# Ordering of the layer-1 combine writes into the two-slot `u` buffer on the vector engine

A Trainium2 kernel in raw Bass, reviewed for correctness before it was run.

## The reference

~~~python
import numpy as np
import jax
import jax.numpy as jnp
def _softmax(x, axis=-1):
    return jax.nn.softmax(x, axis=axis)
def _gelu(x):
    return jax.nn.gelu(x, approximate=True)
def _silu(x):
    return jax.nn.silu(x)
def _sigmoid(x):
    return jax.nn.sigmoid(x)
def _layernorm(x, axis=-1, eps=1e-05):
    m = jnp.mean(x, axis=axis, keepdims=True)
    v = jnp.var(x, axis=axis, keepdims=True)
    return (x - m) / jnp.sqrt(v + eps)
def _scatter_add(tgt, idx, src, axis=0):
    return tgt.at[idx].add(src)
def _segment_sum(src, seg, n):
    return jax.ops.segment_sum(src, seg, n)
kernel_name = 'mk_cond_resid_d1_seqx_r2_4b7b71'
def setup_inputs(seed: int=0):
    np.random.seed(seed)
    _w = jnp.asarray
    def _rec_inputs():
        import jax
        import jax.numpy as jnp
        _rk = jax.random.key(seed)
        x = -0.000125 + 0.9999 * jax.random.normal(jax.random.fold_in(_rk, 1), (16, 512, 512), jnp.float32)
        _lenS = 512 - jax.random.randint(jax.random.fold_in(_rk, 7), (16,), 0, max(1, 512 // 4) + 1, jnp.int32)
        _lenS2 = 512 - jax.random.randint(jax.random.fold_in(_rk, 8), (16,), 0, max(1, 512 // 4) + 1, jnp.int32)
        itok_B_0_7 = jax.random.randint(jax.random.fold_in(_rk, 11), (16,), 0, 8, jnp.int32)
        return (x, itok_B_0_7)
    x, itok_B_0_7 = _rec_inputs()
    def _L0_cond_setup():
        import jax, jax.numpy as jnp
        import numpy as np
        IN, HID, OUT, PART, E = (512, 2048, 512, 128, 8)
        B, N = (16, 1024)
        key = jax.random.key(seed)
        ks = jax.random.split(key, 8)
        s1 = 1.0 / np.sqrt(IN)
        s2 = 1.0 / np.sqrt(HID)
        return {'x': jax.random.normal(ks[0], (B, N, IN), dtype=jnp.float32), 'indices': jax.random.randint(ks[1], (B,), 0, E, dtype=jnp.int64), 'W1': jax.random.uniform(ks[2], (IN, HID), jnp.float32, -s1, s1), 'b1': jax.random.uniform(ks[3], (HID,), jnp.float32, -s1, s1), 'W2': jax.random.uniform(ks[4], (HID, OUT - PART), jnp.float32, -s2, s2), 'b2': jax.random.uniform(ks[5], (OUT - PART,), jnp.float32, -s2, s2), 'We': jax.random.uniform(ks[6], (E, HID, PART), jnp.float32, -s2, s2), 'be': jax.random.uniform(ks[7], (E, PART), jnp.float32, -s2, s2)}
    _L0_cond_all = _L0_cond_setup()
    _L0_cond_in = {k: v for k, v in _L0_cond_all.items() if k in ('W1', 'b1', 'W2', 'b2', 'We', 'be')}
    del _L0_cond_all
    return {'x': x, 'itok_B_0_7': itok_B_0_7, 'L0_cond_W1': _L0_cond_in['W1'], 'L0_cond_b1': _L0_cond_in['b1'], 'L0_cond_W2': _L0_cond_in['W2'], 'L0_cond_b2': _L0_cond_in['b2'], 'L0_cond_We': _L0_cond_in['We'], 'L0_cond_be': _L0_cond_in['be']}
def reference(x, itok_B_0_7, L0_cond_W1, L0_cond_b1, L0_cond_W2, L0_cond_b2, L0_cond_We, L0_cond_be):
    import jax
    import jax.numpy as jnp
    def _L0_cond_ref(x, indices, W1, b1, W2, b2, We, be):
        import jax, jax.numpy as jnp
        import numpy as np
        IN, HID, OUT, PART, E = (512, 2048, 512, 128, 8)
        B, N = (16, 1024)
        h = jax.nn.gelu(jnp.einsum('bni,ih->bnh', x, W1) + b1, approximate=False)
        shared_x = jnp.einsum('bnh,ho->bno', h, W2) + b2
        We_sel = We[indices]
        be_sel = be[indices]
        expert_x = jnp.einsum('bnh,bhp->bnp', h, We_sel) + be_sel[:, None, :]
        return jnp.concatenate([shared_x, expert_x], axis=-1)
    x = x + _L0_cond_ref(x, itok_B_0_7, L0_cond_W1, L0_cond_b1, L0_cond_W2, L0_cond_b2, L0_cond_We, L0_cond_be)
    return x
_drawn_inputs = setup_inputs
def setup_inputs(seed=0):
    import zlib
    import numpy as np
    out = dict(_drawn_inputs(seed))
    spreads = {}
    factors = {'L0_cond_b1': 6.363, 'L0_cond_b2': 4.872, 'L0_cond_be': 8.0}
    for name, (base, spread) in spreads.items():
        noise = np.random.default_rng([zlib.crc32(name.encode()), seed]).standard_normal(out[name].shape)
        drawn = base * np.exp(spread * noise) if base else spread * noise
        out[name] = jnp.asarray(drawn.astype(out[name].dtype))
    for name, factor in factors.items():
        out[name] = (out[name] * factor).astype(out[name].dtype)
    return out
~~~

## The kernel before

This version failed with a data race:

~~~text
RaceCondition: Single-core race (core 0)
WRITE(u) without proper synchronization with prior op READ(u) which is DVE instruction #62, but this WRITE is only synchronized with DVE instructions through #61.
Prior Instruction I-1328 : DVE TensorScalarPtr wait:S[h_hi_done]>=1 out=[dt.float16@h_ring_set+2048:[[16384, 128], [1, 2048]]] in=[dt.float32@u_set:[[4096, 128], [1, 2048]], dt.float32@scale_set+1:[[4, 128], [1, 1]], dt.float16@h_ring_set:[[16384, 128], [1, 2048]]] op0=AluOpType.mult reverse0=False op1=AluOpType.subtract reverse1=False apply_transpose=False is_tensor_scalar_addr=False is_scalar_tensor_tensor=True is_tensor_tensor_scan=False negate_second_output=False  update:S[h_lo_done]++1
Current Instruction I-1335 : DVE TensorTensor wait:S[l1_done]>=16 out=[dt.float32@u_set:[[4096, 128], [512, 2], [1, 256]]] in=[dt.float32@banks_set+512:[[2048, 128], [1, 512]], dt.float32@kept_set:[[1536, 128], [1, 512]]] op=AluOpType.add  update:S[c11_added]++1
~~~

~~~python
from contextlib import ExitStack
import concourse.bass as bass
from concourse import mybir
P = 128
B, N, IN, HID, OUT = 16, 512, 512, 2048, 512
PART, E = 128, 8
SHARED = OUT - PART
NH = N // 2
KC = IN // P
KH = KC // 2
HT = HID // P
OT = OUT // P
ST = SHARED // P
D = 4
C = HT // D
OPS = 7
BLOCK = KH * 2 * P
LAG = 2
WARM, WARM_MORE = 32, 14
F32 = mybir.dt.float32
F16 = mybir.dt.float16
I32 = mybir.dt.int32
BF16 = mybir.dt.bfloat16
ALU = mybir.AluOpType
ACT = mybir.ActivationFunctionType
AX = mybir.AxisListType
P1, P2, P6, P5, P7, P4, P3 = range(OPS)
W_OP = {P1: 0, P2: 1, P6: 4, P5: 3, P7: 5, P4: 2, P3: 6}
T_OF = {P6: 0, P5: 1, P7: 2, P4: 3}
T_READY = {P5: 1, P6: 2, P7: 3, P4: 4}
S_READY = {P5: 1, P6: 2, P7: 3, P3: 4}
BANK_A, BANK_B, BANK_C = range(3)
BANK = {P1: BANK_A, P2: BANK_B, P6: BANK_A, P5: BANK_C, P7: BANK_A, P4: BANK_A, P3: BANK_C}
OPENS = (P1, P2, P5)
UNITS = (2, 2, 3, 2, 2, 3, 2)
W2_READY = (1, 3, 4, 2)
EXP_MASK = 0x7F800000
EXP_MIN = float(27 << 23)
TOP_SUMS, TOP = 12, 14
def build(nc, x, idx, w1, w2, we, b1, b2, be, out):
    with ExitStack() as ctx:
        def sb(name, shape, dt):
            return ctx.enter_context(nc.sbuf_tensor(name, shape, dt))
        def sem(name):
            return ctx.enter_context(nc.semaphore(name))
        w1_hi = sb("w1_hi", [P, D, OPS, KH, 2, P], F16)
        w1_lo = sb("w1_lo", [P, D, OPS, KH, 2, P], F16)
        w2_hi = sb("w2_hi", [P, D, C, SHARED], F16)
        w2_lo = sb("w2_lo", [P, D, C, SHARED], F16)
        e_hi = sb("e_hi", [P, D, C, PART], F16)
        e_lo = sb("e_lo", [P, D, C, PART], F16)
        e_raw = sb("e_raw", [P, D, C * PART], F32)
        w2_stage = sb("w2_stage", [P, 2, C * SHARED], F32)
        x_raw = sb("x_raw", [P, 2, KC, N], F32)
        x_hi = sb("x_hi", [P, OPS, KH, NH], F16)
        x_lo = sb("x_lo", [P, OPS, KH, NH], F16)
        t_sum = sb("t_sum", [P, 4, KH, NH], F32)
        u = sb("u", [P, 2, C, N], F32)
        kept = sb("kept", [P, 3, 2, NH], F32)
        h_ring = sb("h_ring", [P, D, 2, C * N], F16)
        b1_sb = sb("b1_sb", [P, HT], F32)
        b2_sb = sb("b2_sb", [P, ST], F32)
        be_sb = sb("be_sb", [P, 2], F32)
        ones = sb("ones", [P, N], BF16)
        gelu_warm = sb("gelu_warm", [P, 1], F32)
        w_max = sb("w_max", [P, 2 * D + 1], BF16)
        first_x_max = sb("first_x_max", [P, KC], BF16)
        x_max = sb("x_max", [P, 2], BF16)
        e_max = sb("e_max", [P, 1], BF16)
        h_slope = sb("h_slope", [P, 1], F32)
        h_base = sb("h_base", [P, 1], F32)
        w1_top_all = sb("w1_top_all", [P, 1], F32)
        exps = sb("exps", [P, 2], I32)
        w_exps = sb("w_exps", [P, 1], I32)
        e_exps = sb("e_exps", [P, 1], I32)
        first_top = sb("first_top", [P, 1], F32)
        w2_top_all = sb("w2_top_all", [P, 1], F32)
        w1_scale = sb("w1_scale", [P, D], F32)
        w1_inv = sb("w1_inv", [P, D], F32)
        w2_scale = sb("w2_scale", [P, 1], F32)
        e_scale = sb("e_scale", [P, 1], F32)
        out_inv = sb("out_inv", [P, 2], F32)
        scale = sb("scale", [P, 2, 2], F32)
        inv = sb("inv", [P, 2, 2], F32)
        undo1 = sb("undo1", [P, 2, D], F32)
        undo2 = sb("undo2", [P, 2, 2], F32)
        banks = ctx.enter_context(nc.psum_tensor("banks", [P, 4, 2, NH], F32))
        out_ps = ctx.enter_context(nc.psum_tensor("out_ps", [P, OT, N], F32))
        tops = banks[:, 3, 0]
        w1_tops, w2_tops, first_x_tops = tops[:, 0:D], tops[:, D:2 * D], tops[:, 2 * D:2 * D + KC]
        x_tops, e_tops = tops[:, 12:14], tops[:, 14:15]
        x_loaded = [sem("x_loaded_even"), sem("x_loaded_odd")]
        first_x_loaded = [sem(f"first_x_loaded{k}") for k in range(KC)]
        w1_loaded = [sem(f"w1_loaded{d}") for d in range(D)]
        w2_loaded = [sem(f"w2_loaded{d}") for d in range(D)]
        e_loaded = sem("e_loaded")
        b1_loaded = sem("b1_loaded")
        b2_loaded = sem("b2_loaded")
        out_stored = [sem(f"out_stored{o}") for o in range(OT)]
        ones_set = sem("ones_set")
        first_x_max_done = sem("first_x_max_done")
        first_x_all_done = sem("first_x_all_done")
        x_max_read = sem("x_max_read")
        x_max_done = sem("x_max_done")
        x_all_done = sem("x_all_done")
        w1_max_done = sem("w1_max_done")
        w1_all_done = sem("w1_all_done")
        w2_max_done = sem("w2_max_done")
        w2_all_done = sem("w2_all_done")
        e_max_done = sem("e_max_done")
        e_all_done = sem("e_all_done")
        first_step = sem("first_step")
        first_h_scaled = sem("first_h_scaled")
        x_step = sem("x_step")
        e_step = sem("e_step")
        x_scaled = sem("x_scaled")
        w1_scaled = sem("w1_scaled")
        w2_scaled = sem("w2_scaled")
        e_scaled = sem("e_scaled")
        t_added = sem("t_added")
        s_added = sem("s_added")
        x_hi_done = sem("x_hi_done")
        x_lo_done = sem("x_lo_done")
        w1_hi_done = sem("w1_hi_done")
        w1_lo_done = sem("w1_lo_done")
        first_w1_hi = sem("first_w1_hi")
        first_w1_lo = sem("first_w1_lo")
        w2_hi_done = sem("w2_hi_done")
        w2_lo_done = sem("w2_lo_done")
        e_hi_done = sem("e_hi_done")
        e_lo_done = sem("e_lo_done")
        h_hi_done = sem("h_hi_done")
        h_lo_done = sem("h_lo_done")
        l1_done = sem("l1_done")
        l2_done = sem("l2_done")
        copies_done = sem("copies_done")
        c11_added = sem("c11_added")
        c22_added = sem("c22_added")
        c12_added = sem("c12_added")
        c21_read = sem("c21_read")
        gelu_done = sem("gelu_done")
        residual_done = sem("residual_done")
        out_summed = sem("out_summed")
        out_ready = sem("out_ready")
        def h_slot(d):
            return h_ring[:, d].rearrange("p a n -> p (a n)").bitcast(F32)
        def w1_raw(d):
            if d == 2:
                return x_raw[:, 1].rearrange("p k n -> p (k n)")
            if d == 3:
                return t_sum[:, :, :, :].rearrange("p a k n -> p (a k n)")
            return h_slot(2 - d)
        def s_sum(d):
            return u[:, 1].rearrange("p c n -> p (c n)") if d == 1 else h_slot({0: 3, 2: 0, 3: 3}[d])
        def w2_raw(d):
            return w2_stage[:, d] if d < 2 else h_slot({2: 2, 3: 1}[d])[:, :C * SHARED]
        def x_block(par, kh, nh):
            return x_raw[:, par, KH * kh:KH * (kh + 1), NH * nh:NH * (nh + 1)]
        def x_operand(par, i):
            if i in T_OF:
                return t_sum[:, T_OF[i]]
            return {P1: x_block(par, 0, 0), P2: x_block(par, 1, 0), P3: x_block(par, 1, 1)}[i]
        def w_operand(d, i):
            k = W_OP[i]
            if k < 3:
                return w1_raw(d)[:, (k + 1) * BLOCK:(k + 2) * BLOCK]
            return s_sum(d)[:, (k - 3) * BLOCK:(k - 2) * BLOCK]
        def flat(t, d, a, n):
            return t[:, d, a:a + n].rearrange("p a k j c -> p (a k j c)")
        def group_free(engine, b, d):
            if d < D - 1:
                engine.wait_ge(l2_done, (D - 1) * b + d + 1)
            else:
                engine.wait_ge(out_summed, OT * b + OT)
        block = ctx.enter_context(nc.Block())
        @block.sync
        def _(sp):
            def load_x(b, par, k):
                sp.dma_start(x_raw[:, par, k], x[bass.ds(b, 1), :, k].rearrange("a p n -> (a p) n")
                             ).then_inc(x_loaded[par], 16)
            def load_w1(d):
                sp.dma_start(w1_raw(d), w1[d]).then_inc(w1_loaded[d], 16)
            def load_w2(d):
                sp.dma_start(w2_raw(d), w2[d]).then_inc(w2_loaded[d], 16)
            def load_expert(b, par, after=None):
                e = sp.value_load(idx[0:1, bass.ds(b, 1)], min_val=0, max_val=E - 1)
                if after is not None:
                    sp.wait_ge(e_lo_done, after)
                sp.dma_start(e_raw[:, :, :].rearrange("p d n -> p (d n)"),
                             we[bass.ds(e, 1)].rearrange("a p n -> (a p) n")).then_inc(e_loaded, 16)
                sp.dma_start(be_sb[:, par:par + 1],
                             be[bass.ds(e, 1)].rearrange("a p n -> (a p) n")).then_inc(e_loaded, 16)
            def store(b, par, o):
                sp.wait_ge(out_ready, OT * b + o + 1)
                sp.dma_start(out[bass.ds(b, 1), o].rearrange("a p n -> (a p) n"),
                             x_raw[:, par, o]).then_inc(out_stored[o], 16)
            def reload_x(b, par, k):
                sp.wait_ge(out_stored[k], 16 * (b - 1))
                load_x(b, par, k)
            for k in range(KC):
                sp.dma_start(x_raw[:, 0, k], x[0, :, k]).then_inc(first_x_loaded[k], 16)
            load_w1(0)
            load_w1(1)
            sp.dma_start(b1_sb[:, :], b1).then_inc(b1_loaded, 16)
            load_w1(2)
            load_w2(0)
            load_w2(1)
            load_expert(0, 0)
            sp.dma_start(b2_sb[:, :], b2).then_inc(b2_loaded, 16)
            sp.wait_ge(x_lo_done, OPS)
            load_w1(3)
            sp.wait_ge(first_w1_lo, OPS)
            load_w2(2)
            sp.wait_ge(w1_lo_done, 2)
            load_w2(3)
            sp.wait_ge(w1_lo_done, 4)
            for k in range(KC):
                load_x(1, 1, k)
            load_expert(1, 1, D)
            with sp.Fori(0, B // 2 - 1) as pair:
                for par in (0, 1):
                    b = 2 * pair + par
                    store(b, par, 0)
                    store(b, par, 1)
                    reload_x(b + 2, par, 0)
                    store(b, par, 2)
                    reload_x(b + 2, par, 1)
                    store(b, par, 3)
                    reload_x(b + 2, par, 2)
                    reload_x(b + 2, par, 3)
                    load_expert(b + 2, par, D * b + 2 * D)
            for b in (B - 2, B - 1):
                for o in range(OT):
                    store(b, b % 2, o)
            for o in range(OT):
                sp.wait_ge(out_stored[o], 16 * B)
        @block.gpsimd
        def _(pool):
            def subtract(to, a, b):
                return nc.gpsimd.tensor_tensor(to, a, b, ALU.subtract)
            def add_s(d, part):
                a21, a11, a12, a22 = (w1_raw(d)[:, k * BLOCK:(k + 1) * BLOCK] for k in range(4))
                s1, s2, s3, s4 = (s_sum(d)[:, k * BLOCK:(k + 1) * BLOCK] for k in range(4))
                if part == 0:
                    pool.wait_ge(w1_loaded[d], 16)
                    nc.gpsimd.tensor_tensor(s1, a21, a22, ALU.add).then_inc(s_added, 1)
                    pool.wait_ge(s_added, 4 * d + 1)
                    subtract(s2, s1, a11).then_inc(s_added, 1)
                elif part == 1:
                    subtract(s3, a11, a21).then_inc(s_added, 1)
                else:
                    pool.wait_ge(s_added, 4 * d + 3)
                    subtract(s4, a12, s2).then_inc(s_added, 1)
            def add_t(b, par, part):
                b11, b12, b21, b22 = (x_block(par, k, n) for k in (0, 1) for n in (0, 1))
                if part == 0:
                    subtract(t_sum[:, 1], b12, b11).then_inc(t_added, 1)
                    pool.wait_ge(t_added, 4 * b + 1)
                    if b == 0:
                        for k in (KH, KH + 1):
                            pool.wait_ge(first_x_loaded[k], 16)
                    subtract(t_sum[:, 0], b22, t_sum[:, 1]).then_inc(t_added, 1)
                elif part == 1:
                    subtract(t_sum[:, 2], b22, b12).then_inc(t_added, 1)
                else:
                    pool.wait_ge(t_added, 4 * b + 3)
                    subtract(t_sum[:, 3], b21, t_sum[:, 0]).then_inc(t_added, 1)
            for k in range(KH):
                pool.wait_ge(first_x_loaded[k], 16)
            for part in range(3):
                add_t(0, 0, part)
                add_s(0, part)
            for d in range(1, D):
                if d == D - 1:
                    pool.wait_ge(first_w1_lo, OPS)
                for part in range(3):
                    add_s(d, part)
            pool.wait_ge(w1_lo_done, 2 * D - 2)
            for b in range(1, B):
                pool.wait_ge(x_loaded[b % 2], 64 * ((b + 1) // 2))
                pool.wait_ge(x_lo_done, OPS * b)
                for part in range(3):
                    add_t(b, b % 2, part)
        @block.scalar
        def _(act):
            def x_split(b, par, i):
                if i in T_OF:
                    act.wait_ge(t_added, 4 * b + T_READY[i])
                if not (isinstance(b, int) and b == 0):
                    act.wait_ge(l1_done, OPS * (D * b - 1) + i + 1)
                act.wait_ge(x_scaled, b + 1)
                nc.scalar.activation(x_hi[:, i], x_operand(par, i), ACT.Copy,
                                     scale=scale[:, par, 0:1]).then_inc(x_hi_done, 1)
            def first_w1_split(i):
                act.wait_ge(w1_scaled, 1)
                if i in S_READY:
                    act.wait_ge(s_added, S_READY[i])
                nc.scalar.activation(flat(w1_hi, 0, W_OP[i], 1), w_operand(0, i), ACT.Copy,
                                     scale=w1_scale[:, 0:1]).then_inc(first_w1_hi, 1)
            def w1_split(d, sums):
                act.wait_ge(w1_scaled, d + 1)
                if sums:
                    act.wait_ge(s_added, 4 * d + 4)
                    nc.scalar.activation(flat(w1_hi, d, 3, 4), s_sum(d), ACT.Copy,
                                         scale=w1_scale[:, d:d + 1]).then_inc(w1_hi_done, 1)
                else:
                    nc.scalar.activation(flat(w1_hi, d, 0, 3), w1_raw(d)[:, BLOCK:], ACT.Copy,
                                         scale=w1_scale[:, d:d + 1]).then_inc(w1_hi_done, 1)
            def first_h_split(d):
                act.wait_ge(first_h_scaled, 1)
                act.wait_ge(gelu_done, d + 1)
                if d == 0:
                    act.wait_ge(w1_lo_done, 4)
                else:
                    act.wait_ge(w2_lo_done, 2)
                nc.scalar.activation(h_ring[:, d, 0], u[:, d].rearrange("p c n -> p (c n)"), ACT.Copy,
                                     scale=scale[:, 0, 1:2]).then_inc(h_hi_done, 1)
            def w2_split(d):
                act.wait_ge(w2_scaled, 1)
                nc.scalar.activation(w2_hi[:, d].rearrange("p c n -> p (c n)"), w2_raw(d), ACT.Copy,
                                     scale=w2_scale[:, :]).then_inc(w2_hi_done, 1)
            def e_split(b, d):
                act.wait_ge(e_scaled, b + 1)
                if not (isinstance(b, int) and b == 0):
                    group_free(act, b - 1, d)
                nc.scalar.activation(e_hi[:, d].rearrange("p c n -> p (c n)"), e_raw[:, d], ACT.Copy,
                                     scale=e_scale[:, :]).then_inc(e_hi_done, 1)
            def residual(b, par):
                act.wait_ge(x_lo_done, OPS * (b + 1))
                act.wait_ge(e_loaded, 32 * (b + 1))
                for o in range(OT):
                    bias = b2_sb[:, o:o + 1] if o < ST else be_sb[:, par:par + 1]
                    done = nc.scalar.activation(x_raw[:, par, o], x_raw[:, par, o], ACT.Identity, bias=bias)
                done.then_inc(residual_done, 1)
            def keep(b, d, k):
                s = D * b + d
                first = isinstance(b, int) and s == 0
                act.wait_ge(l1_done, OPS * s + 2 * k + 1)
                if not first:
                    act.wait_ge((c11_added, c12_added, c22_added)[k], s)
                nc.scalar.activation(kept[:, k], banks[:, BANK_A], ACT.Copy).then_inc(copies_done, 1)
            def gelus(b, par, d):
                s = D * b + d
                un, to = undo1[:, par, d:d + 1], u[:, d % 2]
                act.wait_ge(c22_added, s + 1)
                for j in range(2):
                    t = to[:, 2 + j, NH:]
                    nc.scalar.activation(t, t, ACT.Gelu, scale=un, bias=b1_sb[:, C * d + 2 + j:C * d + 3 + j])
                act.wait_ge(l1_done, OPS * s + P4 + 1)
                if not (isinstance(b, int) and s < 2):
                    act.wait_ge(h_lo_done, s - 1)
                for j in range(2):
                    done = nc.scalar.activation(to[:, 2 + j, :NH], banks[:, BANK_A, j], ACT.Gelu, scale=un,
                                                bias=b1_sb[:, C * d + 2 + j:C * d + 3 + j])
                done.then_inc(c21_read, 1)
                act.wait_ge(c12_added, s + 1)
                for j in range(2):
                    done = nc.scalar.activation(to[:, j], to[:, j], ACT.Gelu, scale=un,
                                                bias=b1_sb[:, C * d + j:C * d + j + 1])
                done.then_inc(gelu_done, 1)
            def batch(b, par, last=False):
                keep(b, 0, 0)
                keep(b, 0, 1)
                keep(b, 0, 2)
                gelus(b, par, 0)
                keep(b, 1, 0)
                e_split(b, 0)
                keep(b, 1, 1)
                e_split(b, 1)
                keep(b, 1, 2)
                gelus(b, par, 1)
                residual(b, par)
                keep(b, 2, 0)
                keep(b, 2, 1)
                e_split(b, 2)
                keep(b, 2, 2)
                gelus(b, par, 2)
                closing(b, par, last)
            def closing(b, par, last):
                keep(b, 3, 0)
                if not last:
                    x_split(b + 1, 1 - par, P1)
                    x_split(b + 1, 1 - par, P2)
                keep(b, 3, 1)
                e_split(b, 3)
                keep(b, 3, 2)
                if not last:
                    x_split(b + 1, 1 - par, P6)
                    x_split(b + 1, 1 - par, P5)
                gelus(b, par, 3)
                if not last:
                    for i in (P7, P4, P3):
                        x_split(b + 1, 1 - par, i)
            act.wait_ge(ones_set, 1)
            nc.scalar.activation(gelu_warm[:, :], ones[:, 0:1], ACT.Gelu)
            for i in (P1, P2, P6, P5):
                x_split(0, 0, i)
            for i in (P1, P2, P6, P5):
                first_w1_split(i)
            keep(0, 0, 0)
            for i in (P7, P4):
                x_split(0, 0, i)
                first_w1_split(i)
            keep(0, 0, 1)
            x_split(0, 0, P3)
            first_w1_split(P3)
            keep(0, 0, 2)
            w1_split(1, False)
            w1_split(1, True)
            act.wait_ge(b1_loaded, 16)
            gelus(0, 0, 0)
            keep(0, 1, 0)
            keep(0, 1, 1)
            w1_split(2, False)
            keep(0, 1, 2)
            w1_split(2, True)
            gelus(0, 0, 1)
            first_h_split(0)
            keep(0, 2, 0)
            keep(0, 2, 1)
            keep(0, 2, 2)
            gelus(0, 0, 2)
            w2_split(0)
            e_split(0, 0)
            w2_split(3)
            first_h_split(1)
            w1_split(3, False)
            w1_split(3, True)
            w2_split(1)
            e_split(0, 1)
            w2_split(2)
            act.wait_ge(b2_loaded, 16)
            residual(0, 0)
            e_split(0, 2)
            closing(0, 0, False)
            with act.Fori(0, B // 2 - 1) as pair:
                batch(2 * pair + 1, 1)
                batch(2 * pair + 2, 0)
            batch(B - 1, 1, last=True)
        @block.vector
        def _(dve):
            def top(to, of):
                return nc.vector.tensor_reduce(to, of, AX.X, ALU.max, apply_absolute_value=True)
            def power(of, e, to_inv, to_scale, high, step, base):
                nc.vector.tensor_scalar(e, of.bitcast(I32), EXP_MASK, None, ALU.bitwise_and).then_inc(step, 1)
                dve.wait_ge(step, base + 1)
                nc.vector.tensor_scalar(to_inv.bitcast(I32), e, EXP_MIN, -float(high << 23), ALU.max, ALU.add
                                        ).then_inc(step, 1)
                dve.wait_ge(step, base + 2)
                return nc.vector.tensor_scalar(to_scale.bitcast(I32), to_inv.bitcast(I32), -1.0, float(254 << 23),
                                               ALU.mult, ALU.add)
            def split_lo(to, of, s, hi):
                return nc.vector.scalar_tensor_tensor(to, of, s, hi, ALU.mult, ALU.subtract)
            def first_x_top(k):
                dve.wait_ge(first_x_loaded[k], 16)
                top(first_x_max[:, k:k + 1], x_raw[:, 0, k]).then_inc(first_x_max_done, 1)
            def h_top(b):
                return nc.vector.tensor_scalar(x_max[:, 1:2], x_max[:, 0:1], h_slope[:, :], h_base[:, :], ALU.mult, ALU.add
                                               ).then_inc(x_max_done, 1)
            def x_top(b, par, loads):
                dve.wait_ge(x_loaded[par], 64 * loads)
                top(x_max[:, 0:1], x_raw[:, par].rearrange("p k n -> p (k n)")).then_inc(x_max_read, 1)
                dve.wait_ge(x_max_read, b)
                h_top(b)
            def e_top(b):
                dve.wait_ge(e_loaded, 32 * (b + 1))
                top(e_max[:, :], e_raw[:, :, :].rearrange("p d n -> p (d n)")).then_inc(e_max_done, 1)
            def w1_top(d):
                dve.wait_ge(w1_loaded[d], 16)
                top(w_max[:, d:d + 1], w1_raw(d)).then_inc(w1_max_done, 1)
            def w2_top(d):
                dve.wait_ge(w2_loaded[d], 16)
                top(w_max[:, D + d:D + d + 1], w2_raw(d)).then_inc(w2_max_done, 1)
            def x_scales(b, par):
                base = 2 * b - 2
                dve.wait_ge(x_all_done, b + 1)
                nc.vector.tensor_scalar(exps[:, :], x_tops.bitcast(I32), EXP_MASK, None, ALU.bitwise_and
                                        ).then_inc(x_step, 1)
                dve.wait_ge(x_step, base + 1)
                for k, high in enumerate((TOP_SUMS, TOP)):
                    done = nc.vector.tensor_scalar(inv[:, par, k:k + 1].bitcast(I32), exps[:, k:k + 1], EXP_MIN,
                                                   -float(high << 23), ALU.max, ALU.add)
                done.then_inc(x_step, 1)
                dve.wait_ge(x_step, base + 2)
                nc.vector.tensor_scalar(scale[:, par].bitcast(I32), inv[:, par].bitcast(I32), -1.0, float(254 << 23),
                                        ALU.mult, ALU.add)
                nc.vector.tensor_scalar(undo1[:, par], w1_inv[:, :], inv[:, par, 0:1], None, ALU.mult
                                        ).then_inc(x_scaled, 1)
            def e_scales(b, par):
                dve.wait_ge(e_all_done, b + 1)
                power(e_tops, e_exps[:, :], out_inv[:, 1:2], e_scale[:, :], TOP, e_step, 2 * b)
                nc.vector.tensor_scalar(undo2[:, par], out_inv[:, :], inv[:, par, 1:2], None, ALU.mult
                                        ).then_inc(e_scaled, 1)
            def first_x_scale():
                dve.wait_ge(first_x_all_done, 1)
                nc.vector.tensor_reduce(first_top[:, :], first_x_tops, AX.X, ALU.max).then_inc(first_step, 1)
                dve.wait_ge(first_step, 1)
                power(first_top[:, :], exps[:, 0:1], inv[:, 0, 0:1], scale[:, 0, 0:1], TOP_SUMS, first_step, 1
                      ).then_inc(x_scaled, 1)
            def w1_scales(d):
                dve.wait_ge(w1_all_done, d + 1 if d < 2 else 3)
                power(w1_tops[:, d:d + 1], w_exps[:, :], w1_inv[:, d:d + 1], w1_scale[:, d:d + 1], TOP_SUMS,
                      first_step, 2 * d + (3 if d < 2 else 5))
                nc.vector.tensor_scalar(undo1[:, 0, d:d + 1], w1_inv[:, d:d + 1], inv[:, 0, 0:1], None, ALU.mult
                                        ).then_inc(w1_scaled, 1)
            def first_h_top():
                base = 7
                dve.wait_ge(w1_max_done, D)
                nc.vector.tensor_reduce(w1_top_all[:, :], w_max[:, :D], AX.X, ALU.max).then_inc(first_step, 1)
                dve.wait_ge(first_step, base + 1)
                nc.vector.tensor_scalar(h_slope[:, :], w1_top_all[:, :], float(KC), None, ALU.mult)
                dve.wait_ge(b1_loaded, 16)
                top(h_base[:, :], b1_sb[:, :])
                dve.wait_ge(first_x_max_done, KC)
                nc.vector.tensor_reduce(x_max[:, 0:1], first_x_max[:, :], AX.X, ALU.max).then_inc(first_step, 1)
                dve.wait_ge(first_step, base + 2)
                h_top(0)
            def first_h_scale():
                base = 2 * D + 5
                dve.wait_ge(x_all_done, 1)
                power(x_tops[:, 1:2], exps[:, 1:2], inv[:, 0, 1:2], scale[:, 0, 1:2], TOP, first_step, base
                      ).then_inc(first_h_scaled, 1)
            def w2_scales():
                base = 2 * D + 7
                dve.wait_ge(w2_all_done, 1)
                nc.vector.tensor_reduce(w2_top_all[:, :], w2_tops, AX.X, ALU.max).then_inc(first_step, 1)
                dve.wait_ge(first_step, base + 1)
                power(w2_top_all[:, :], w_exps[:, :], out_inv[:, 0:1], w2_scale[:, :], TOP, first_step, base + 1
                      ).then_inc(w2_scaled, 1)
            def x_split(b, par, i):
                dve.wait_ge(x_hi_done, OPS * b + i + 1)
                split_lo(x_lo[:, i], x_operand(par, i), scale[:, par, 0:1], x_hi[:, i]).then_inc(x_lo_done, 1)
            def first_w1_split(i):
                dve.wait_ge(first_w1_hi, i + 1)
                split_lo(flat(w1_lo, 0, W_OP[i], 1), w_operand(0, i), w1_scale[:, 0:1],
                         flat(w1_hi, 0, W_OP[i], 1)).then_inc(first_w1_lo, 1)
            def w1_split(d, sums):
                dve.wait_ge(w1_hi_done, 2 * d if sums else 2 * d - 1)
                a, n, of = (3, 4, s_sum(d)) if sums else (0, 3, w1_raw(d)[:, BLOCK:])
                split_lo(flat(w1_lo, d, a, n), of, w1_scale[:, d:d + 1], flat(w1_hi, d, a, n)).then_inc(w1_lo_done, 1)
            def w2_split(d):
                dve.wait_ge(w2_hi_done, W2_READY[d])
                split_lo(w2_lo[:, d].rearrange("p c n -> p (c n)"), w2_raw(d), w2_scale[:, :],
                         w2_hi[:, d].rearrange("p c n -> p (c n)")).then_inc(w2_lo_done, 1)
            def e_split(b, d):
                dve.wait_ge(e_hi_done, D * b + d + 1)
                split_lo(e_lo[:, d].rearrange("p c n -> p (c n)"), e_raw[:, d], e_scale[:, :],
                         e_hi[:, d].rearrange("p c n -> p (c n)")).then_inc(e_lo_done, 1)
            def h_split(b, par, d):
                s = D * b + d
                dve.wait_ge(gelu_done, s + 1)
                of = u[:, d % 2].rearrange("p c n -> p (c n)")
                if isinstance(b, int) and b == 0:
                    dve.wait_ge(first_h_scaled, 1)
                    if d == 0:
                        dve.wait_ge(w1_lo_done, 4)
                    elif d < D - 1:
                        dve.wait_ge(w2_lo_done, 2 * d)
                    else:
                        dve.wait_ge(w1_lo_done, 2 * D - 2)
                else:
                    group_free(dve, b - 1, d)
                if not (isinstance(b, int) and s < 2):
                    nc.vector.tensor_scalar(h_ring[:, d, 0], of, scale[:, par, 1:2], None, ALU.mult
                                            ).then_inc(h_hi_done, 1)
                dve.wait_ge(h_hi_done, s + 1)
                split_lo(h_ring[:, d, 1], of, scale[:, par, 1:2], h_ring[:, d, 0]).then_inc(h_lo_done, 1)
            def c11(b, d):
                s = D * b + d
                dve.wait_ge(copies_done, 3 * s + 1)
                dve.wait_ge(l1_done, OPS * s + P2 + 1)
                if isinstance(b, int) and s == 1:
                    dve.wait_ge(w1_lo_done, 2)
                nc.vector.tensor_tensor(u[:, d % 2, 0:2, :NH], banks[:, BANK_B], kept[:, 0], ALU.add
                                        ).then_inc(c11_added, 1)
            def c22(b, d):
                s = D * b + d
                dve.wait_ge(l1_done, OPS * s + P5 + 1)
                dve.wait_ge(copies_done, 3 * s + 3)
                nc.vector.tensor_tensor(u[:, d % 2, 2:4, NH:], banks[:, BANK_C], kept[:, 2], ALU.add
                                        ).then_inc(c22_added, 1)
            def c12(b, d):
                s = D * b + d
                dve.wait_ge(l1_done, OPS * s + P3 + 1)
                nc.vector.tensor_tensor(u[:, d % 2, 0:2, NH:], banks[:, BANK_C], kept[:, 1], ALU.add
                                        ).then_inc(c12_added, 1)
            def finish(b, par, o):
                dve.wait_ge(out_summed, OT * b + o + 1)
                dve.wait_ge(residual_done, b + 1)
                un = undo2[:, par, 0:1] if o < ST else undo2[:, par, 1:2]
                nc.vector.scalar_tensor_tensor(x_raw[:, par, o], out_ps[:, o], un, x_raw[:, par, o],
                                               ALU.mult, ALU.add).then_inc(out_ready, 1)
            def batch(b, par, loads=None):
                h_split(b - 1, 1 - par, 3)
                c11(b, 0)
                e_top(b)
                c22(b, 0)
                c12(b, 0)
                h_split(b, par, 0)
                c11(b, 1)
                e_scales(b, par)
                finish(b - 1, 1 - par, 0)
                e_split(b, 0)
                c22(b, 1)
                finish(b - 1, 1 - par, 1)
                e_split(b, 1)
                c12(b, 1)
                finish(b - 1, 1 - par, 2)
                h_split(b, par, 1)
                finish(b - 1, 1 - par, 3)
                c11(b, 2)
                c22(b, 2)
                e_split(b, 2)
                c12(b, 2)
                closing(b, par, loads)
            def closing(b, par, loads):
                if loads is not None:
                    x_top(b + 1, 1 - par, loads)
                h_split(b, par, 2)
                c11(b, 3)
                if loads is not None:
                    x_scales(b + 1, 1 - par)
                    x_split(b + 1, 1 - par, P1)
                    x_split(b + 1, 1 - par, P2)
                e_split(b, 3)
                c22(b, 3)
                if loads is not None:
                    x_split(b + 1, 1 - par, P6)
                    x_split(b + 1, 1 - par, P5)
                c12(b, 3)
                if loads is not None:
                    for i in (P7, P4, P3):
                        x_split(b + 1, 1 - par, i)
            nc.vector.memset(ones[:, :], 1.0).then_inc(ones_set, 1)
            for k in range(KC):
                first_x_top(k)
            first_x_scale()
            x_split(0, 0, P1)
            x_split(0, 0, P2)
            w1_top(0)
            w1_scales(0)
            first_w1_split(P1)
            first_w1_split(P2)
            for i in (P6, P5):
                x_split(0, 0, i)
                first_w1_split(i)
            w1_top(1)
            for i in (P7, P4):
                x_split(0, 0, i)
                first_w1_split(i)
            w1_scales(1)
            x_split(0, 0, P3)
            first_w1_split(P3)
            c11(0, 0)
            w1_split(1, False)
            c22(0, 0)
            w1_split(1, True)
            w1_top(2)
            c12(0, 0)
            w1_top(3)
            first_h_top()
            w1_scales(2)
            w1_scales(3)
            w1_split(2, False)
            c11(0, 1)
            c22(0, 1)
            w1_split(2, True)
            c12(0, 1)
            first_h_scale()
            h_split(0, 0, 0)
            w2_top(0)
            w2_top(1)
            c11(0, 2)
            w2_top(2)
            c22(0, 2)
            w2_top(3)
            e_top(0)
            c12(0, 2)
            w2_scales()
            w2_split(0)
            e_scales(0, 0)
            e_split(0, 0)
            w2_split(3)
            h_split(0, 0, 1)
            w1_split(3, False)
            w1_split(3, True)
            w2_split(1)
            e_split(0, 1)
            w2_split(2)
            e_split(0, 2)
            closing(0, 0, 1)
            with dve.Fori(0, B // 2 - 1) as pair:
                batch(2 * pair + 1, 1, pair + 1)
                batch(2 * pair + 2, 0, pair + 2)
            batch(B - 1, 1)
            h_split(B - 1, 1, 3)
            for o in range(OT):
                finish(B - 1, 1, o)
        @block.tensor
        def _(pe):
            def product(ps, hi, lo, v_hi, v_lo, start, stop):
                nc.tensor.matmul(ps, hi, v_hi, start=start, stop=False, skip_group_check=True)
                nc.tensor.matmul(ps, hi, v_lo, start=False, stop=False, skip_group_check=True)
                return nc.tensor.matmul(ps, lo, v_hi, start=False, stop=stop, skip_group_check=True)
            def layer1(b, d, i):
                s = D * b + d
                begun = not (isinstance(b, int) and s == 0)
                if isinstance(b, int) and b == 0:
                    if d == 0:
                        pe.wait_ge(first_w1_lo, i + 1)
                    elif i in (P1, P6):
                        pe.wait_ge(w1_lo_done, 2 * d - 1 if i == P1 else 2 * d)
                if d == 0:
                    pe.wait_ge(x_lo_done, OPS * b + i + 1)
                if i == P1 and begun:
                    pe.wait_ge(c21_read, s)
                if i == P2 and begun:
                    pe.wait_ge(c11_added, s)
                if i == P5 and begun:
                    pe.wait_ge(c12_added, s)
                if i == P6:
                    pe.wait_ge(copies_done, 3 * s + 1)
                if i == P7:
                    pe.wait_ge(copies_done, 3 * s + 2)
                if i == P4:
                    pe.wait_ge(copies_done, 3 * s + 3)
                if i == P3:
                    pe.wait_ge(c22_added, s + 1)
                for j in range(2):
                    for k in range(KH):
                        last = product(banks[:, BANK[i], j], w1_hi[:, d, W_OP[i], k, j], w1_lo[:, d, W_OP[i], k, j],
                                       x_hi[:, i, k], x_lo[:, i, k], i in OPENS and j == 0 and k == 0,
                                       j == 1 and k == KH - 1)
                last.then_inc(l1_done, 1)
            def layer2(b, d, unit, first=False):
                o, c = unit // C, unit % C
                s = D * b + d
                if unit == 0:
                    pe.wait_ge(h_lo_done, s + 1)
                    if first:
                        pe.wait_ge(w2_lo_done, W2_READY[d])
                if o == ST and c == 0:
                    pe.wait_ge(e_lo_done, s + 1)
                if d == 0 and c == 0 and not first:
                    pe.wait_ge(out_ready, OT * (b - 1) + o + 1)
                if o < ST:
                    hi, lo = (w[:, d, c, o * P:(o + 1) * P] for w in (w2_hi, w2_lo))
                else:
                    hi, lo = e_hi[:, d, c], e_lo[:, d, c]
                v = slice(c * N, (c + 1) * N)
                last = product(out_ps[:, o], hi, lo, h_ring[:, d, 0, v], h_ring[:, d, 1, v], d == 0 and c == 0,
                               d == D - 1 and c == C - 1)
                if d == D - 1 and c == C - 1:
                    last.then_inc(out_summed, 1)
                elif unit == OT * C - 1:
                    last.then_inc(l2_done, 1)
            def total(to, of):
                return nc.tensor.matmul(to, ones[:, :P], of, start=True, stop=True, skip_group_check=True)
            def w1_total(a, n):
                pe.wait_ge(w1_max_done, a + n)
                total(w1_tops[:, a:a + n], w_max[:, a:a + n]).then_inc(w1_all_done, n)
            def x_total(b):
                pe.wait_ge(x_max_done, b + 1)
                total(x_tops, x_max[:, :]).then_inc(x_all_done, 1)
            def e_total(b):
                pe.wait_ge(e_max_done, b + 1)
                total(e_tops, e_max[:, :]).then_inc(e_all_done, 1)
            def step(b, d, last=False):
                unit = 0
                for i in range(OPS):
                    layer1(b, d, i)
                    if d == 1 and i == P2:
                        e_total(b)
                    if d == D - 1 and i == P6 and not last:
                        x_total(b + 1)
                    for _ in range(UNITS[i]):
                        if d >= LAG:
                            layer2(b, d - LAG, unit)
                        else:
                            layer2(b - 1, d - LAG + D, unit)
                        unit += 1
            def first_steps():
                for i in range(OPS):
                    layer1(0, 0, i)
                    if i == P7:
                        w1_total(1, 1)
                for i in range(OPS):
                    layer1(0, 1, i)
                    if i == P5:
                        w1_total(2, 2)
                x_total(0)
                for i in range(OPS):
                    layer1(0, 2, i)
                pe.wait_ge(w2_max_done, D)
                total(w2_tops, w_max[:, D:2 * D]).then_inc(w2_all_done, 1)
                e_total(0)
                for unit in range(OT * C):
                    layer2(0, 0, unit, True)
                unit = 0
                for i in range(OPS):
                    layer1(0, D - 1, i)
                    if i == P5:
                        x_total(1)
                    for _ in range(UNITS[i]):
                        layer2(0, 1, unit, True)
                        unit += 1
            pe.wait_ge(ones_set, 1)
            for _ in range(WARM):
                nc.tensor.matmul(out_ps[:, OT - 1], ones[:, :P], ones[:, :], start=True, stop=True)
            pe.wait_ge(first_x_max_done, KC)
            total(first_x_tops, first_x_max[:, :]).then_inc(first_x_all_done, 1)
            for _ in range(WARM_MORE):
                nc.tensor.matmul(out_ps[:, OT - 1], ones[:, :P], ones[:, :], start=True, stop=True)
            w1_total(0, 1)
            first_steps()
            pe.wait_ge(w2_lo_done, D)
            with pe.Fori(1, B - 1) as b:
                for d in range(D):
                    step(b, d)
            for d in range(D):
                step(B - 1, d, True)
            for d in (D - 2, D - 1):
                for unit in range(OT * C):
                    layer2(B - 1, d, unit)
def kernel(x, itok_B_0_7, L0_cond_W1, L0_cond_b1, L0_cond_W2, L0_cond_b2, L0_cond_We, L0_cond_be):
    import numpy as np
    import concourse.bacc as bacc
    from concourse.bass_utils import run_bass_kernel_spmd
    w1 = np.asarray(L0_cond_W1).reshape(2, KH, P, 2, D, 2, P)
    w1 = w1.transpose(4, 2, 3, 0, 1, 5, 6)
    w1 = w1[:, :, (1, 0, 0, 1), (0, 0, 1, 1)]
    def by_group(a):
        a = np.asarray(a)
        a = a.reshape(a.shape[:-2] + (2, D, 2, P, a.shape[-1]))
        lead = tuple(range(a.ndim - 5))
        i, d, j, p, n = range(a.ndim - 5, a.ndim)
        return a.transpose(lead + (d, p, i, j, n))
    arrays = {
        "x": np.asarray(x).reshape(B, N, KC, P).transpose(0, 3, 2, 1),
        "idx": np.asarray(itok_B_0_7).reshape(1, B),
        "w1": w1.reshape(D, P, 4 * BLOCK),
        "w2": by_group(L0_cond_W2).reshape(D, P, C * SHARED),
        "we": by_group(L0_cond_We).transpose(0, 2, 1, 3, 4, 5).reshape(E, P, HID),
        "b1": by_group(np.asarray(L0_cond_b1).reshape(HID, 1)).transpose(1, 0, 2, 3, 4).reshape(P, HT),
        "b2": np.asarray(L0_cond_b2).reshape(ST, P).T,
        "be": np.asarray(L0_cond_be).reshape(E, P, 1),
    }
    arrays = {f"{k}_dram": np.ascontiguousarray(a) for k, a in arrays.items()}
    nc = bacc.Bacc("TRN2", target_bir_lowering=False, num_devices=1)
    args = [nc.dram_tensor(k, a.shape, mybir.dt.from_np(a.dtype), kind="ExternalInput").ap()
            for k, a in arrays.items()]
    out = nc.dram_tensor("out_dram", (B, OT, P, N), F32, kind="ExternalOutput").ap()
    build(nc, *args, out)
    got = run_bass_kernel_spmd(nc, [arrays], core_ids=[0]).results[0]["out_dram"]
    return got.transpose(0, 3, 1, 2).reshape(B, N, OUT)
~~~

## The change

The kernel runs a 16-batch MLP (shared part plus a per-batch expert) with Winograd-style layer-1 products and split fp16 operands, synchronised by hand across the engines. `u` holds the pre- and post-GELU hidden groups in two slots, so step `s` writes where step `s - 2` was. The change makes `c11` wait until the low split of step `s - 2` has finished reading its slot, as the ScalarE GELU code already does. Step 1 keeps its own wait on the W1 sums that lived in slot 1, and step 0 needs none.

~~~diff
--- before.py
+++ after.py
@@ -570,8 +570,10 @@
                 dve.wait_ge(copies_done, 3 * s + 1)
                 dve.wait_ge(l1_done, OPS * s + P2 + 1)
                 if isinstance(b, int) and s == 1:
                     dve.wait_ge(w1_lo_done, 2)
+                elif not (isinstance(b, int) and s == 0):
+                    dve.wait_ge(h_lo_done, s - 1)
                 nc.vector.tensor_tensor(u[:, d % 2, 0:2, :NH], banks[:, BANK_B], kept[:, 0], ALU.add
                                         ).then_inc(c11_added, 1)
             def c22(b, d):
                 s = D * b + d
~~~

## The check

The check is the build for the chip, then a run in the instruction-level simulator with its race detector on. The run must end, and the outputs must be finite and agree with the reference within bounds. The ways it can end:

A. it passes
B. a data race: two accesses to the same memory (SBUF, PSUM or DRAM) that nothing orders, a PSUM bank conflict among them
C. a semaphore race: a wait that different increments can meet, or an increment or clear that is not ordered with a wait and can change what the wait sees
D. deadlock or hang: instructions wait on each other for ever, whether the build finds the cycle, the simulator stops, or the run times out
E. NaN or inf turns up in an output or on the way
F. wrong values: finite, but they differ from the reference by more than the check allows
G. a read of memory that was never written or still holds another tile's data, or an access out of bounds
H. the build refuses the kernel: no space, an operand or instruction that the hardware rules do not allow, or a check of the builder such as low-precision accumulation
I. the chip stops the program with an error

## The review, before the run

**The reported pair.** The reader is `h_split(0, 0, 0)`, whose low split makes `h_lo_done` 1. The writer is `c11(0, 2)`; its `l1_done>=16` is 7·2+1+1. The new wait there is `h_lo_done >= s - 1 = 1`, which is exactly that reader. ScalarE's `first_h_split(0)` also read slot 0, and it is covered because DVE already waited for `h_hi_done >= 1`.

**Other writers of `u`.**
- `c22` and `c12` of a step follow its `c11` in DVE order, so they inherit the wait.
- `gelus` waits for `c22_added` before its in-place half. It waits for `h_lo_done >= s - 1` before writing the C21 half.
- Step 1 overwrites `s_sum(1)` after `w1_lo_done >= 2`.

**Can the new wait hang?** The needed split is always earlier in DVE order.
- `c11(0,2)` follows `h_split(0,0,0)`, and `c11(0,3)` follows `h_split(0,0,1)`.
- `c11(b,0)` needs `h_split(b-1,2)`, from the previous `closing`. `c11(b,1)` needs `h_split(b-1,3)`, first in the batch.
- `c11(b,2)` and `c11(b,3)` need `h_split(b,0)` and `h_split(b,1)`, both earlier in `batch`.
- In the loop `b` is an expression, so the `elif` is taken with `s - 1`, the form `gelus` already uses.

**Why only the prologue lacked it.** In the loop, PE runs `layer2(b,0)` units, which wait for `h_lo_done`, before P2 of step (b,2). `l1_done` therefore carried the order. `first_steps` runs all of `layer1(0,2)` before `layer2(0,0)`.

**Prologue storage aliases after that point.**
- `h_ring[:,1]` over `w2_raw(3)`: `w2_lo_done >= 2`, and `W2_READY[3]` is 2.
- `h_ring[:,2]` over `w2_raw(2)`: `w2_lo_done >= 4`.
- `h_ring[:,3]` over `s_sum(3)`: `h_split(b - 1, ...)` in the loop skips the `w1_lo_done` branch and its `out_summed` wait is 0. PE waited for `w1_lo_done >= 6` at P6 of step 3, and DVE learns it through `l1_done` in `c22(0,3)`.
- `t_sum` over `w1_raw(3)`: Pool waits for `w1_lo_done >= 6`.
- `x_raw[:,1]` over `w1_raw(2)`: SP waits for `w1_lo_done >= 4`.

**Steady state.**
- `kept`: each copy waits for the matching `c11/c12/c22_added >= s`.
- Banks A, B, C: PE waits for `copies_done`, `c21_read`, `c11_added`, `c12_added` and `c22_added` before each reuse. `out_ps` is guarded by `out_ready`.
- `x_hi/x_lo`: `l1_done >= 7(4b-1)+i+1`.
- `scale[:,par]` rewritten by `x_scales(b)`: the last DVE reader is `h_split(b-2,3)`, known by `c11(b-1,1)` waiting for `4(b-1)`.
- `e_scale`: the last DVE read reaches `e_top` through `e_lo_done`, SP and `e_loaded`.
- `undo2`: ordered through `out_ready`, the store, the reload and `x_loaded`.
- `h_hi_done`: two ScalarE increments, then DVE ones only after DVE waited for 2.
- DMA counts: `x_loaded` in 64s, `e_loaded` in 32s, `out_stored` 16·16 at the end. Reloads wait for `16*(b-1)`.

**Least trusted place.** All the `tops` share PSUM bank 3. In the prologue PE issues `e_total(0)` right after the W2 total, and it needs only `e_max_done >= 1`. `w2_scales` on DVE needs only `w2_all_done >= 1`. So the write of column 14 and the read of columns 4 to 7 have no semaphore order. The bytes differ. In time, `c12(0,2)`, 512 elements from PSUM, lies between `e_top(0)` and `w2_scales`. By the VectorE cycle table in the Trainium skill's "VectorE: DVE Perf Modes" that is roughly 650 ns, while `e_total(0)` is one single-column matmul. They should not overlap; only a checker that demands order for the whole bank would object. Every other use of bank 3 is ordered by a max semaphore or by `c22_added`.

**Numerics.** Scales keep operands below 2^15 (TOP 14; sums of four at 12), and the hi/lo products are unchanged. No new reads of unwritten memory, and no shape change.

Chances: A 0.80, B 0.11, C 0.01, D 0.03, E 0.01, F 0.02, G 0.01, H 0.01, I 0.00.
Forecast: A.

## The result

The version failed with a data race.

~~~text
PsumBankConflict: PSUM bank conflict (core 0): PE WRITE(banks) and the earlier DVE READ(banks) both use PSUM bank 3, partitions 0-31, and nothing orders them: the earlier instruction is DVE instruction #71 and engine PE is only synchronized with DVE instructions through #69. Two engines may not access one 2048-byte PSUM bank within the same 32-partition quadrant at the same time, reads included and whether or not their bytes overlap (here partitions 0-127 on DVE and 0-127 on PE): the bank is one single-ported RAM per partition and the hardware does not arbitrate. On trn2 the NEFF runs to completion and NRT reports TRAINIUM_NC_ERROR_TYPE_PSUM_COLLISION (NRT_EXEC_COMPLETED_WITH_ERR, code 1004), a colliding read can return corrupted data and a colliding Activation or DVE write is mostly dropped; measured for every pairing of a PE write, an Activation read or write and a DVE read or write in one block, clean across quadrants and across banks. Order the two with a semaphore wait, or put them on different banks. (neuron-cc's scheduler fences such pairs, in a pass concourse does not run; Tile serializes the accesses to each PSUM bank.)
Prior Instruction I-1349 : DVE TensorReduce wait:S[w2_all_done]>=1 out=[dt.float32@w2_top_all_set:[[1, 128], [1, 1]]] in=[dt.float32@banks_set+1540:[[2048, 128], [1, 4]]] op=AluOpType.max axis=AxisListType.X  update:S[first_step]++1
Current Instruction I-2350 :  PE Matmult wait:S[e_max_done]>=1 out=[dt.float32@banks_set+1550:[[2048, 128], [1, 1]]] in=[dt.bfloat16@e_max_set:[[1, 128], [1, 1]], dt.bfloat16@ones_set:[[512, 128], [1, 128]]] start_tensor_calc=True stop_tensor_calc=True tile_size=(128, 128) tile_position=(0, 0)  update:S[e_all_done]++1
~~~

## The repair

A later version passed the same check. Against the failing version:

~~~diff
--- before.py
+++ after.py
@@ -790,14 +790,17 @@
                     layer1(0, 1, i)
                     if i == P5:
                         w1_total(2, 2)
+                pe.wait_ge(w1_scaled, D)
                 x_total(0)
                 for i in range(OPS):
                     layer1(0, 2, i)
                 pe.wait_ge(w2_max_done, D)
+                pe.wait_ge(first_h_scaled, 1)
                 total(w2_tops, w_max[:, D:2 * D]).then_inc(w2_all_done, 1)
-                e_total(0)
                 for unit in range(OT * C):
                     layer2(0, 0, unit, True)
+                    if unit == 0:
+                        e_total(0)
                 unit = 0
                 for i in range(OPS):
                     layer1(0, D - 1, i)
~~~

## Which parts matter

Each of these was run through the same check:

- only the part of the repair at lines 793 to 793 (from `x_total(0)`) of the failing version: failed with a data race, as before
- only the part of the repair at lines 797 to 801 (from `total(w2_tops, w_max[:, D:2 * D]).then_inc(w2_all_done, 1)`) of the failing version: passed the check

## Why

**The pair.** The totals of the per-partition maxima all go through one PSUM bank: `tops = banks[:, 3, 0]`. `w2_tops` is columns 4 to 7 of it and `e_tops` is column 14. The message shows both: the DVE read starts at `banks_set+1540` (1536 + 4) and the PE write is at `banks_set+1550` (1536 + 14). The bytes differ, but both operands cover partitions 0-127 of bank 3.

**The lines.** In `first_steps`, PE issues `total(w2_tops, w_max[:, D:2 * D]).then_inc(w2_all_done, 1)` and then `e_total(0)`. The second waits only through `pe.wait_ge(e_max_done, b + 1)`, that is `e_max_done >= 1`. On DVE the code order is `e_top(0)`, `c12(0, 2)`, `w2_scales()`. The first instruction of `w2_scales` is the reduce that reads `w2_tops`.

**The count.** The earlier message puts the low split of `h_split(0, 0, 0)` at DVE #62. In code order `w2_top(0)` and `w2_top(1)` are #63 and #64, `c11(0, 2)` is #65, `w2_top(2)` #66, `c22(0, 2)` #67, `w2_top(3)` #68, `e_top(0)` #69, `c12(0, 2)` #70, and the reduce #71. Waiting for `e_max_done >= 1` tells PE about DVE through #69, as the message says. The reduce is two instructions later. `w2_all_done` orders the reduce after the W2 total, but nothing orders it against the next matmul.

**Not made by this change.** The pair is the same in the version before. That run stopped at `c11(0, 2)`, #65, before the reduce at #71. The new `h_lo_done` wait let the run go on to the next fault.

**What removes it.** The part at lines 797 to 801 passes alone. It moves `e_total(0)` behind unit 0 of `layer2(0, 0, unit, True)`. That unit waits for `w2_lo_done >= W2_READY[0]`, which is 1. The first `w2_lo_done` increment comes from `w2_split(0)`, which follows `w2_scales()` on DVE and, through `w2_hi_done` and `w2_scaled`, needs its result. So PE now knows of an instruction later than the reduce. This is a real order and not a silenced check. It adds no cycle: on DVE `w2_split(0)` precedes `e_scales(0, 0)`, the first wait on `e_all_done`, and on ScalarE `w2_split(0)` precedes `e_split(0, 0)`, which needs the result of `e_scales(0, 0)`.

**What does not.** `pe.wait_ge(w1_scaled, D)` alone fails as before, and the other part passes without it. The code shows why it adds no order. Before `x_total(0)`, P3 of step 1 already waits for `c22_added >= 2`, and `c22(0, 1)` follows `w1_scales(3)` on DVE.

`pe.wait_ge(first_h_scaled, 1)` lies inside the passing part and was not run apart from the move. By the code it is redundant: `w2_max_done >= 4` comes from `w2_top(3)`, which follows `first_h_scale()` on DVE. It also stands before the W2 total, so it cannot order `e_total(0)` after a reduce that comes later. By the code, then, the move by itself orders this pair (not run).

## On a chip

An overlap would do harm: the tool message and the Trainium skill's page "PSUM — Partial Sum Buffer" both say that a PE write and a VectorE read in one bank and quadrant collide even on disjoint columns, giving error 1004 and possibly a corrupted read, here of the values that set `w2_scale`. Whether they would meet is not shown. `c12(0, 2)` normally separates them in time by some hundreds of nanoseconds, by an estimate from the skill's cycle formulas, but no semaphore enforces that.

## The review in hindsight

The review found the exact pair and named it the least trusted place, yet forecast A and gave B 0.11. The step that went wrong is "They should not overlap; only a checker that demands order for the whole bank would object." It had already stated that the two accesses "have no semaphore order", and then closed the suspicion with an estimated time gap and with "The bytes differ."

Neither closes it. The check runs with a race detector, and the earlier message complained of a write "without proper synchronization", which is a matter of order and not of time. Letter B itself lists a PSUM bank conflict. The skill's PSUM rule guards by bank and quadrant, not by address, so different columns of `banks[:, 3, 0]` are no defence.

Counting DVE instructions from the printed #62 would have shown the gap before this run: `e_max_done` is raised at #69 and the reduce is #71. The same count shows that the earlier run stopped at #65 and so never tested this pair. The rest of the bank 3 argument stands: `c22_added` does order `x_total(0)` behind the `w1_scales` reads.

## What to carry to other kernels

When small results share one PSUM bank, list every engine's access to that bank and demand an order through semaphores for each pair on different engines that shares a quadrant, whatever columns they use. A favourable time gap is not an order; such a pair on different engines, shown to have no semaphore order, neither direct nor through other waits, should be counted as a race. When a change repairs one reported race, the code behind the point where the run stopped is still untested, so look there for the next unordered pair.
